# A change to a kernel

A Trainium2 kernel in raw Bass. Each change is traced through the code before it is run; then its result is given, and at the end why.

## The inputs

The reference program's inputs, by name, type and shape:

~~~text
L0_attn_x: float32 [8, 512, 256]
L0_attn_W_attn: float32 [256, 768]
L0_attn_b_attn: float32 [768]
L0_attn_W_proj: float32 [256, 256]
L0_attn_b_proj: float32 [256]
L0_attn_bias_table: float32 [32, 16]
L0_ffn_Wg: float32 [8, 256]
L0_ffn_W1: float32 [8, 512, 256]
L0_ffn_b1: float32 [8, 512]
L0_ffn_A1: float32 [8, 16, 256]
L0_ffn_B1: float32 [8, 512, 16]
L0_ffn_W2: float32 [8, 256, 512]
L0_ffn_b2: float32 [8, 256]
L0_ffn_A2: float32 [8, 16, 512]
L0_ffn_B2: float32 [8, 256, 16]
L0_ffn_W3: float32 [8, 512, 256]
L0_ffn_b3: float32 [8, 512]
L0_ffn_A3: float32 [8, 16, 256]
L0_ffn_B3: float32 [8, 512, 16]
L0_c: float32 [8, 256]
L0_wmod: float32 [256, 1536]
~~~

## The kernel

This version passes the check below. Parts that the changes do not touch are left out, as marked.

~~~python
from contextlib import ExitStack
import numpy as np
import concourse.bass as bass
from concourse import mybir
F32 = mybir.dt.float32
F32R = mybir.dt.float32r
I32 = mybir.dt.int32
U32 = mybir.dt.uint32
ALU = mybir.AluOpType
ACT = mybir.ActivationFunctionType
AX = mybir.AxisListType
P = 128
B, T, C = 8, 512, 256
H = 16
D = C // H
E, R, HID = 8, 16, 512
TT = T // P
KC = C // P
HK = HID // P
HH = H // 2
NBUCKET = 32
EPS = 1e-5
MASKED = -1e30
LIN = T + P - 1
# ... lines 25 to 30 stand in the diff
P_AT = {3: 0, 2: 512, 1: 896, 0: 1152}
TR_AT = {0: (0, 0), 1: (1, 0), 3: (1, 384), 2: (2, 0)}
PT_AT = {0: 0, 1: 512, 3: 896, 2: 1024}
TR_SLOT = [(0, 512), (512, 512), (1024, 256)]
NPROB = 1280
STEPS = H
# ... lines 37 to 42 left out
LONG = ["q", "k", "q1", "k1", "v0", "v1", "pr0", "pr1", "lg", "pos"]
# ... lines 44 to 47 left out
def step_tasks(kind, i, places=(AUX_MID, AUX_END)):
    names = [place[i] for place in places if i in place]
    if kind == "end":
# ... lines 51 to 53 left out
def reads_of(kind, i, place):
    here = step_tasks(kind, i, [(AUX_MID, AUX_END)[place]])
    before = step_tasks(kind, i, [AUX_MID]) if place else step_tasks(kind, i - 1, [AUX_END])
    return [t for t in before if t in LONG] + [t for t in here if t not in LONG]
def tasks(kind):
    return [t for i in range(STEPS) for t in step_tasks(kind, i)]
def start_turn(kind, b):
# ... lines 61 to 67 left out
    return pro + first + (B - 2) * loop + (last if kind == "end" else 0)
# ... lines 69 to 71 left out
def transposed_head(kind, b, i):
    if i >= LAG:
        return None if kind == "end" else (b, i - LAG)
    return None if kind == "first" else (b - 1, H - LAG + i)
def values_part(kind, b, i):
# ... lines 77 to 79 left out
    if (back and kind == "first") or (not back and kind == "end"):
        return None
    return b - back, g, part
def each_batch(eng, body):
    body("first", 0)
    with eng.Fori(1, B - 1) as b:
        body("loop", b)
    body("last", B - 1)
    body("end", B)
def constants():
    v = np.arange(LIN)
    dist = (T - P) + (P - 1) - v
    rp = np.maximum(dist, 0)
    max_exact = NBUCKET // 2
    large = max_exact + (np.log(np.maximum(rp, 1).astype(np.float32) / np.float32(max_exact))
                         / np.float32(np.log(128 / max_exact)) * np.float32(NBUCKET - max_exact)).astype(np.int32)
    bucket = np.where(rp < max_exact, rp, np.minimum(large, NBUCKET - 1))
    bucket = np.where(dist < 0, NBUCKET, bucket)
    onehot = np.zeros((NBUCKET + 1, LIN), np.float32)
    onehot[bucket, v] = 1.0
    return onehot
def setup(nc, sem, x, w_attn, b_qk, b_v, w_proj, b_proj, bias_table, onehot, wg, cT, wmod, mod_d, k):
    with ExitStack() as ctx:
        def sb(name, shape, dt=F32):
            return ctx.enter_context(nc.sbuf_tensor(name, shape, dt))
# ... lines 105 to 118 left out
        mod_ps = ctx.enter_context(nc.psum_tensor("mod_ps", [P, 512], F32))
        row_ps = ctx.enter_context(nc.psum_tensor("row_ps", [P, 2, 512], F32))
        bv_ps = ctx.enter_context(nc.psum_tensor("bv_ps", [P, 512], F32))
        loaded, masked, silu_done, line_made, rows_made, rows_step, rows_kept = (
            sem(n) for n in ("loaded", "masked", "silu_done", "line_made", "rows_made", "rows_step", "rows_kept"))
        mod_made, bv_made, scaled, ones_set, iotas, bp_step, g_signed, pad_cleared = (
            sem(n) for n in ("mod_made", "bv_made", "scaled", "ones_set", "iotas", "bp_step", "g_signed", "pad_cleared"))
        block = ctx.enter_context(nc.Block())
        x0_in, x0_step = sem("x0_in"), sem("x0_step")
# ... lines 128 to 130 left out
        def _(sp):
# ... lines 132 to 145 left out
            sp.dma_start(mod_d, mod_rows[:].rearrange("b n c -> b (n c)")).then_inc(rows_kept, 16)
            sp.wait_ge(rows_kept, 16)
        @block.tensor
        def _(pe):
# ... lines 150 to 155 left out
            for part in range(2):
                for m in range(KC):
                    col = (part * KC + m) * B
                    for kc in range(KC):
                        mm = pe.matmul(mod_ps[:, col:col + B], wmod_cols[:, kc, part * C + m * P:part * C + (m + 1) * P],
                                       k.sc[:, kc, :], start=(kc == 0), stop=(kc == KC - 1))
            mm.then_inc(mod_made, 1)
            for n in range(2):
                for kc in range(KC):
                    mm = pe.matmul(row_ps[0:B, n, :], k.sc[:, kc, :], wm_rows[:, kc, 2 * n:2 * n + 2, :].rearrange("p a n -> p (a n)"),
                                   start=(kc == 0), stop=(kc == KC - 1))
            mm.then_inc(rows_made, 1)
            for kc in range(KC):
                mm = pe.matmul(bv_ps[0:1, 0:C], bv_col[:, kc:kc + 1], k.wp[:, kc, :], start=(kc == 0), stop=(kc == KC - 1))
            mm.then_inc(bv_made, 1)
        @block.scalar
        def _(act):
# ... lines 173 to 177 left out
            nc.scalar.copy(k.line[:, 0:512], line_ps[0:H, 0, :])
            nc.scalar.copy(k.line[:, 512:LIN], line_ps[0:H, 1, 0:LIN - 512])
        @block.vector
        def _(dve):
# ... lines 182 to 206 left out
            for tt in range(TT):
                v.tensor_scalar(k.xin[:, tt, :], k.xin[:, tt, :], mv[:, tt, 0:1], rstd[:, tt, :], ALU.subtract, ALU.mult)
# ... lines 209 to 217 left out
            v.tensor_tensor(k.bp_parts[32:33, :], k.bp_row[:], k.bp_parts[0:1, :].bitcast(F32), ALU.subtract)
# ... lines 219 to 247 left out
def attention(nc, sem, x, line_d, qk_d, x1_d, rows_d, mod_d, k):
    with ExitStack() as ctx:
        def sb(name, shape, dt=F32):
            return ctx.enter_context(nc.sbuf_tensor(name, shape, dt))
# ... lines 252 to 271 left out
        rows = sb("rows", [P, TT, C + 2])
        h2 = rows[:, :, 0:C]
# ... lines 274 to 280 left out
        both = sb("both", [P, TT, E])
# ... lines 282 to 290 left out
        s_bank = [ctx.enter_context(nc.psum_tensor(f"s_bank{i}", [P, 512], F32)) for i in range(4)]
        t_bank = [ctx.enter_context(nc.psum_tensor(f"t_bank{i}", [P, 512], F32)) for i in range(2)]
        y_bank = ctx.enter_context(nc.psum_tensor("y_bank", [P, 512], F32))
        aux = ctx.enter_context(nc.psum_tensor("aux", [P, 512], F32))
        cleared = sem("cleared")
        x_in, xr_in, x1_kept, scattered, preset_in = (
            sem(n) for n in ("x_in", "xr_in", "x1_kept", "scattered", "preset_in"))
        bias_in = [sem(f"bias_in{i}") for i in range(4)]
        lines_out = [sem(f"lines_out{i}") for i in range(4)]
        scored, biased, exped, transposed = (sem(n) for n in ("scored", "biased", "exped", "transposed"))
        pt_dve, pt_act, pv_done, y_copied, y_recip = (sem(n) for n in ("pt_dve", "pt_act", "pv_done", "y_copied", "y_recip"))
        aux_ready, aux_free, hi_done = (sem(n) for n in ("aux_ready", "aux_free", "hi_done"))
        stored = [sem(f"stored{i}") for i in range(2)]
        stacked = [sem(f"stacked{i}") for i in range(2)]
        stats_done, mv_done, var_done, rstd_done, normed = (
            [sem(f"{n}{i}") for i in range(2)] for n in ("stats_done", "mv_done", "var_done", "rstd_done", "normed"))
        mod_b_set, x1_done, h2_scaled, h2_done, rows_named, rows_free = (
            sem(n) for n in ("mod_b_set", "x1_done", "h2_scaled", "h2_done", "rows_named", "rows_free"))
        top_done, idx_done, idxf_done, chosen_done, both_done, summed, carried, gap_done, exp_done, den_done, g1_done, g2_done = (
            sem(n) for n in ("top_done", "idx_done", "idxf_done", "chosen_done", "both_done", "summed", "carried",
                             "gap_done", "exp_done", "den_done", "g1_done", "g2_done"))
        weighed, slot_f_done, slot_done, kept = (sem(n) for n in ("weighed", "slot_f_done", "slot_done", "kept"))
        def nth_part(kind, b, name):
            return 1 if kind == "pro" else 2 * b + (2 if name[1:] else 3)
        def write_lines(eng, g):
            heads = slice(4 * g, 4 * g + 4)
            eng.dma_start(line_d[heads, :, 0:LIN], k.line[heads, :].unsqueeze(1).to_broadcast([4, P, LIN])).then_inc(lines_out[g], 16)
        def load_bias(eng, g):
            heads = slice(4 * g, 4 * g + 4)
            eng.wait_ge(lines_out[g], 16)
            skewed = line_d[heads].rearrange("h r u -> h (r u)")[:, P - 1:P - 1 + P * LIN].rearrange("h (p u) -> p h u", u=LIN)
            eng.dma_start(k.bias_w[:, heads, :], skewed[:, :, 0:T]).then_inc(bias_in[g], 16)
        block = ctx.enter_context(nc.Block())
        @block.sync
        def _(sp):
            def load_x(b):
                sp.dma_start(xin[:], x[b].rearrange("(t p) c -> p t c", p=P)).then_inc(x_in, 16)
            def stack(kind, b, name):
# ... lines 329 to 335 left out
                for hh in range(2):
                    for blk in range(4):
                        part = blk % 2 if i == 0 else blk // 2
                        rows = slice(64 * hh + D * blk, 64 * hh + D * (blk + 1))
                        src = d[part].rearrange("(r a d) t -> a d r t", a=2, d=D)[hh]
                        dst = (q_st[m][rows, hh:HH:2, :] if i == 0 else k_st[m][rows, :, :]).bitcast(F32)
                        sp.dma_start(dst, src).then_inc(stacked[i], 16)
            def load_residual(p):
                sp.wait_ge(rows_free, p + 1)
                sp.dma_start(h2, x[p].rearrange("(t p) c -> p t c", p=P)).then_inc(xr_in, 16)
                sp.dma_start(mod_row[:].rearrange("p n c -> p (n c)"),
                             mod_d[bass.ds(p, 1), 0:3 * C].partition_broadcast(P)).then_inc(xr_in, 16)
            def keep_x1(p):
                sp.wait_ge(x1_done, p + 1)
                sp.dma_start(x1_d[p].rearrange("(t p) c -> p t c", p=P), x1[:]).then_inc(x1_kept, 16)
# ... lines 351 to 373 left out
        def _(pe):
            def task(kind, b, name):
# ... lines 376 to 380 left out
                if name[:2] == "hT":
# ... lines 382 to 384 left out
                    for tt in range(TT):
                        mm = pe.transpose(aux[:, tt * P:(tt + 1) * P], xin[:, tt, kc * P:(kc + 1) * P], k.ident[:])
                elif name in ("q", "q1", "k", "k1"):
                    col = (C if name[0] == "k" else 0) + m * P
                    for kc in range(KC):
                        mm = pe.matmul(aux[:, :], k.wa[:, kc, col:col + P], h_t[:, kc, :], start=(kc == 0), stop=(kc == KC - 1))
                elif name in ("v0", "v1"):
                    col = 2 * C + m * P
                    for tt in range(TT):
                        for kc in range(KC):
                            mm = pe.matmul(aux[:, tt * P:(tt + 1) * P], h_t[:, kc, tt * P:(tt + 1) * P],
                                           k.wa[:, kc, col:col + P], start=(kc == 0), stop=(kc == KC - 1))
                elif name[:3] == "ytr":
                    pe.wait_ge(y_copied, 4 * bb + int(name[-1]) + 1)
                    for tt in range(TT):
                        mm = pe.transpose(aux[:, tt * P:(tt + 1) * P], y_un[:, tt * P:(tt + 1) * P], k.ident[:])
                elif name[:2] == "yT":
                    kc = int(name[-1])
                    for tt in range(TT):
                        mm = pe.transpose(aux[:, tt * P:(tt + 1) * P], y_tok[:, tt, kc * P:(kc + 1) * P], k.ident[:])
                elif name[:2] == "pr":
                    for u in range(2):
                        tt = 2 * int(name[-1]) + u
                        cols = slice(u * C, (u + 1) * C)
                        for kc in range(KC):
                            pe.matmul(aux[:, cols], y_t[:, kc, tt * P:(tt + 1) * P], k.wp[:, kc, :], start=(kc == 0), stop=False)
                        mm = pe.matmul(aux[:, cols], k.ones_r[:], k.bp_parts[:], start=False, stop=True)
                elif name[:3] == "h2T":
                    kc = int(name[-1])
                    pe.wait_ge(h2_done, bb + 1)
                    for tt in range(TT):
                        mm = pe.transpose(aux[:, tt * P:(tt + 1) * P], h2[:, tt, kc * P:(kc + 1) * P], k.ident[:])
                elif name == "lg":
                    for tt in range(TT):
                        for kc in range(KC):
                            mm = pe.matmul(aux[:, tt * E:(tt + 1) * E], h2_t[:, kc, tt * P:(tt + 1) * P], k.wg_sb[:, kc, :],
                                           start=(kc == 0), stop=(kc == KC - 1))
                elif name == "pos":
# ... lines 423 to 428 left out
                    mm = pe.matmul(aux[:, 0:TT * E], k.ones[:], k.carry[:].unsqueeze(1).to_broadcast([P, TT, E]),
                                   start=False, stop=True)
                mm.then_inc(aux_ready, 1)
            def scores(kind, b, h, slots):
                m, hl = h // HH, h % HH
                if hl == 0 and 0 in slots:
                    for i in range(2):
                        pe.wait_ge(stacked[i], 128 * (2 * b + m + 1))
                for j in TILE_ORDER:
                    slot, col = TILE_AT[j]
                    if slot not in slots:
                        continue
                    n = 3 * h + slot
                    if col == 0 and (kind != "first" or n >= 4):
                        pe.wait_ge(exped, 4 * H * b + 4 * ((n - 4) // 3) + EXPS_AFTER_SLOT[(n - 4) % 3])
                    w = (j + 1) * P
                    mm = pe.matmul(s_bank[n % 4][:, col:col + w], q_st[m][:, hl, j * P:(j + 1) * P],
                                   k_st[m][:, hl // 2, 0:w], start=True, stop=True)
                    if j != 2:
                        mm.then_inc(scored, 1)
            def transposes(kind, b, h, slots):
                if 0 in slots:
                    pe.wait_ge(exped, 4 * H * b + 4 * (h + 1))
                for slot in slots:
# ... lines 453 to 459 left out
                    for st in (s for s in (0, 1, 3, 2) if TR_AT[s][0] == slot):
                        for j in range(st, TT):
                            col = TR_AT[st][1] + (j - st) * P
                            src = P_AT[j] + st * P
                            mm = pe.transpose(t_bank[n % 2][:, col:col + P], probs[h % 4][:, src:src + P], k.ident[:])
                    mm.then_inc(transposed, 1)
            def values(kind, b, g, part):
# ... lines 467 to 472 left out
                for st in PV_PARTS[part]:
                    w = (TT - st) * P
                    for hq in range(4):
                        h = 4 * g + hq
                        mm = pe.matmul(y_bank[32 * hq:32 * hq + 32, st * P:T], v_sb[m][:, st, h % HH, :],
                                       probs_t[:, h % 8, PT_AT[st]:PT_AT[st] + w], start=(st == 0), stop=(st == TT - 1),
                                       skip_group_check=True)
                if part == len(PV_PARTS) - 1:
                    mm.then_inc(pv_done, 1)
            for name in AUX_PRO:
                task("pro", 0, name)
            scores("first", 0, 0, (0, 1))
            def body(kind, b):
                for i in range(STEPS):
                    turned, part = transposed_head(kind, b, i), values_part(kind, b, i)
                    after = ((kind, b, i + 1) if i + 1 < H else ("loop", b + 1, 0)) if kind != "end" else None
                    if kind == "last" and i + 1 == H:
                        after = None
                    if kind != "end":
# ... lines 492 to 501 stand in the diff
                        scores(*after, (1,))
                    if i + 1 < STEPS:
                        turned = transposed_head(kind, b, i + 1)
                    else:
                        turned = (b, H - LAG) if kind != "end" else None
# ... lines 507 to 510 left out
                    for name in step_tasks(kind, i, [AUX_END]):
                        task(kind, b, name)
            each_batch(pe, body)
        @block.scalar
        def _(act):
            def task(kind, b, name):
                turn = turn_of(kind, b, name)
                bb = 0 if kind == "pro" else b + 1 if name in AHEAD else b - 1 if name in POST else b
                if name == "pos":
                    act.wait_ge(gap_done, bb + 1)
                    nc.scalar.activation(gexp[:], gap[:], ACT.Exp).then_inc(exp_done, 1)
                if name not in ("hT0", "hT1", "q", "q1", "k", "k1", "v0", "v1", "yT0", "yT1", "h2T0", "h2T1"):
                    return
                act.wait_ge(aux_ready, turn + 1)
                m = 1 if name[1:] == "1" else 0
                if name[:2] == "hT":
                    kc = int(name[-1])
                    act.wait_ge(mod_b_set, bb + 1)
                    nc.scalar.activation(h_t[:, kc, :], aux[:, :], ACT.Identity, bias=mod_b[:, 0, kc:kc + 1],
                                         scale=mod_b[:, 1, kc:kc + 1]).then_inc(aux_free, 1)
                elif name[0] in "qk":
                    i = 0 if name[0] == "q" else 1
                    if kind != "pro":
                        act.wait_ge(stored[i], 32 * (nth_part(kind, b, name) - 1))
                    nc.scalar.activation(part_hi[i][:], aux[:, :], ACT.Identity, bias=k.bqk[:, 2 * i + m:2 * i + m + 1]
                                         ).then_inc(hi_done, 1)
                elif name[0] == "v":
                    if kind == "first":
                        act.wait_ge(cleared, 4)
                    nc.scalar.copy(v_sb[m][:, :, :, 0:D], aux[:, :].rearrange("p (t h d) -> p t h d", t=TT, d=D)
                                   ).then_inc(aux_free, 1)
                elif name[:2] == "yT":
                    nc.scalar.copy(y_t[:, int(name[-1]), :], aux[:, :]).then_inc(aux_free, 1)
                elif name[:3] == "h2T":
                    nc.scalar.copy(h2_t[:, int(name[-1]), :], aux[:, :]).then_inc(aux_free, 1)
            def exps(kind, b, i, slots):
                if 0 in slots and (kind != "first" or i >= 4):
                    act.wait_ge(transposed, 3 * H * b + 3 * (i - 3))
                for j in TILE_ORDER:
                    slot, col = TILE_AT[j]
                    if slot not in slots:
                        continue
                    w = (j + 1) * P
                    act.wait_ge(biased, 4 * H * b + 4 * i + EXPS_AFTER_SLOT[slot])
                    nc.scalar.activation(probs[i % 4][:, P_AT[j]:P_AT[j] + w], s_bank[(3 * i + slot) % 4][:, col:col + w],
                                         ACT.Exp, bias=neg_max[:, i % 4, j:j + 1], scale=-1.0).then_inc(exped, 1)
            def copy_transposed(kind, b, h):
# ... lines 558 to 560 left out
                nc.scalar.copy(probs_t[:, h % 8, 512:1024], t_bank[(3 * h + 1) % 2][:, :]).then_inc(pt_act, 1)
            def copy_sums(kind, b, i, p, g):
# ... lines 563 to 567 left out
                nc.scalar.copy(y_un[:, :], y_bank[:, :]).then_inc(y_copied, 1)
            for name in AUX_PRO:
                task("pro", 0, name)
            def body(kind, b):
                for i in range(STEPS):
                    turned, part = transposed_head(kind, b, i), values_part(kind, b, i - 1)
                    if kind == "first" and i in (1, 4, 8):
                        write_lines(act, (1, 4, 8).index(i) + 1)
                    if kind == "first" and i in (3, 6, 10):
                        load_bias(act, (3, 6, 10).index(i) + 1)
                    if kind == "first" and i == 12:
                        for e in range(E):
# ... lines 580 to 596 stand in the diff
            v = nc.vector
            def ln_stats(i, n, src, ready, value):
                dve.wait_ge(ready, value)
                dve.nop(nofuse=True)
                for tt in range(TT):
                    ins = v.bn_stats(stats[i][:, tt, :], src[:, tt, :])
# ... lines 603 to 608 left out
            def router_choice(p, turn):
# ... lines 610 to 621 left out
                v.tensor_tensor(gap[:], top8[:, :, 1], top8[:, :, 0], ALU.subtract).then_inc(gap_done, 1)
# ... lines 623 to 651 left out
            def task(kind, b, name):
                turn = turn_of(kind, b, name)
                bb = b - 1 if name in POST else b
                if name in ("hT0", "hT1", "v0", "v1", "yT0", "yT1", "h2T0", "h2T1"):
                    return
                m = 1 if name[1:] == "1" else 0
                if name in ("q", "q1", "k", "k1"):
                    i = 0 if name[0] == "q" else 1
                    dve.wait_ge(hi_done, 2 * nth_part(kind, b, name) - 1 + i)
                    v.scalar_tensor_tensor(out=part_lo[i][:], in0=aux[:, :], scalar=k.bqk[:, 2 * i + m:2 * i + m + 1],
                                           in1=part_hi[i][:].bitcast(F32), op0=ALU.add, op1=ALU.subtract).then_inc(aux_free, 1)
                    return
                dve.wait_ge(aux_ready, turn + 1)
                if name[:3] == "ytr":
                    g = int(name[-1])
                    ps = aux[:, :].rearrange("p (t h d) -> p t h d", t=TT, h=4)
                    v.reciprocal(recips[:], ps[:, :, :, D]).then_inc(y_recip, 1)
                    dve.wait_ge(y_recip, 4 * bb + g + 1)
                    v.tensor_tensor(y_tok[:, :, 4 * D * g:4 * D * (g + 1)].rearrange("p t (h d) -> p t h d", h=4),
                                    ps[:, :, :, 0:D], recips[:].unsqueeze(3).to_broadcast([P, TT, 4, D]), ALU.mult
                                    ).then_inc(aux_free, 1)
                elif name[:2] == "pr":
                    i = int(name[-1])
                    dve.wait_ge(x1_kept, 16 * (bb + 1))
                    dve.wait_ge(xr_in, 32 * (bb + 1))
                    v.tensor_tensor(x1[:, 2 * i:2 * i + 2, :], aux[:, :].rearrange("p (u c) -> p u c", u=2),
                                    mod_row[:, 0:1, :].to_broadcast([P, 2, C]), ALU.mult).then_inc(aux_free, 1)
                elif name == "lg":
                    router_choice(bb, turn)
                elif name == "pos":
                    router_slots(bb, turn)
# ... lines 683 to 686 left out
            for name in AUX_PRO:
                task("pro", 0, name)
            def last_rows():
                dve.wait_ge(rstd_done[1], B)
                for tt in range(TT):
                    ins = v.tensor_scalar(rows[:, tt, 0:C], x1[:, tt, :], mv[1][:, tt, 0:1], rstd[1][:, tt:tt + 1],
                                          ALU.subtract, ALU.mult)
# ... lines 694 to 710 left out
            def copy_transposed(kind, b, h, slot):
                if slot == 0 and (kind != "first" or h >= 8):
                    dve.wait_ge(pv_done, 4 * b + h // 4 - 1)
                at, w = TR_SLOT[slot]
                dve.wait_ge(transposed, 3 * H * b + 3 * h + slot + 1)
                v.tensor_copy(probs_t[:, h % 8, at:at + w], t_bank[(3 * h + slot) % 2][:, 0:w]).then_inc(pt_dve, 1)
            def body(kind, b):
                for i in range(STEPS):
# ... lines 719 to 721 left out
                    if kind != "end":
# ... lines 723 to 725 left out
                    if kind != "end":
# ... lines 727 to 729 left out
                    if i == 10 and kind != "first":
                        if kind == "end":
# ... lines 732 to 734 left out
                        if kind == "end":
                            last_rows()
                    if kind != "end":
                        add_bias(kind, b, i, (2,))
                    for name in reads_of(kind, i, 0):
                        task(kind, b, name)
                    if turned:
                        copy_transposed(kind, *turned, 2)
                    for name in reads_of(kind, i, 1):
                        task(kind, b, name)
            each_batch(dve, body)
        @block.gpsimd
        def _(pool):
# ... lines 748 to 755 left out
            def normalise(i, n, src, dst):
# ... lines 757 to 759 left out
                for tt in range(TT):
                    ins = g.tensor_scalar(dst[:, tt, :], src[:, tt, :], mv[i][:, tt, 0:1], rstd[i][:, tt:tt + 1],
                                          ALU.subtract, ALU.mult)
# ... lines 763 to 765 left out
            def after(kind, b):
                p = b - 1
                if kind == "end":
# ... lines 769 to 781 left out
                g.tensor_tensor(rows[:, :, C], rows[:, :, C], k.to_next[:], ALU.add)
# ... lines 783 to 785 left out
                g.tensor_copy(rows[:, :, C + 1], idxf[:, 0, :]).then_inc(rows_named, 1)
# ... lines 787 to 791 left out
                for n in range(2 * TT):
                    g.indirect_dma_start(rows_d, bass.IndirectOffsetOnAxis(ap=slot_b[:, n:n + 1].bitcast(U32), axis=0),
                                         rows[:, n % TT, :], None).then_inc(scattered, 16)
# ... lines 795 to 798 left out
            g.tensor_copy(rows[:, :, C], k.token[:])
            set_mod_b(0)
            def body(kind, b):
                if kind in ("first", "loop"):
                    pool.wait_ge(aux_free, start_turn(kind, b))
                    pool.nop(nofuse=True)
                    set_mod_b(b + 1)
                    normalise(0, b + 1, xin, xin)
# ... lines 807 to 821 stand in the diff
        second = sb("second", [P, 2])
        names = sb("names", [P, 2, 2])
        goal = sb("goal", [P, 2], I32)
        x_hi = sb("x_hi", [P, KC, FT], F32R)
        x_lo = sb("x_lo", [P, KC, FT], F32R)
        silu = sb("silu", [P, HK, FT])
# ... lines 828 to 831 left out
        cnt = sb("cnt", [P, E], I32)
        cnt_up = sb("cnt_up", [P, E], I32)
        cnt_sh = sb("cnt_sh", [P, E], I32)
        n_tiles = sb("n_tiles", [P, E], I32)
        h_bank = [ctx.enter_context(nc.psum_tensor(f"h_bank{i}", [P, 512], F32)) for i in range(4)]
        yb = [ctx.enter_context(nc.psum_tensor(f"yb{i}", [P, 512], F32)) for i in range(2)]
# ... lines 838 to 845 stand in the diff
        names_taken, second_done, goal_set = (sem(n) for n in ("names_taken", "second_done", "goal_set"))
        h_ready, silu_ready, h_read, g_hi_done, g_split, y_ready, y_read, y_kept, y_gone = (
            sem(n) for n in ("h_ready", "silu_ready", "h_read", "g_hi_done", "g_split", "y_ready", "y_read", "y_kept", "y_gone"))
        def tile_counts(eng):
            eng.wait_ge(cnt_done, 4)
            n, base = [], [0]
            for e in range(E):
# ... lines 853 to 870 stand in the diff
                sp.dma_start(rows_d[bass.ds(last + e * REGION, FT), :].rearrange("(u p) c -> p u c", p=P), k.padding[:]
                             ).then_inc(padded, 16)
            sp.wait_ge(padded, 16 * E)
            def load_rows(first_row, g):
                sp.wait_ge(turned, g + 1)
                sp.wait_ge(names_taken, g + 1)
                sp.dma_start(tile_in[:], rows_d[bass.ds(first_row, FT), :].rearrange("(u p) c -> p u c", p=P)
                             ).then_inc(rows_in, 16)
            load_rows(0, 0)
# ... lines 880 to 889 stand in the diff
            for e in range(E):
                if e:
                    load_rows(e * REGION, base[e])
# ... lines 893 to 898 stand in the diff
            sp.wait_ge(x1_in, 32 * B)
        @block.tensor
        def _(pe):
            pe.matmul(cnt_bank[:, 0:E], k.ones[:], k.carry[:], start=True, stop=True).then_inc(counted, 1)
            def fold(e, j):
                if e == 0:
                    bank = h_bank[j % 4]
                    if j >= 4:
                        pe.wait_ge(merged, j - 3)
# ... lines 908 to 925 stand in the diff
                    for kc in range(KC):
                        mm = pe.transpose(turn_bank[:, kc * FT + u * P:kc * FT + (u + 1) * P],
                                          tile_in[:, u, kc * P:(kc + 1) * P], k.ident[:])
                mm.then_inc(turned, 1)
            def tile(e, g, folds):
                hi, lo = w_hi[e % 2], w_lo[e % 2]
                pe.wait_ge(x_split, g + 1)
                for m in range(HK):
                    pe.wait_ge(h_read, 4 * g + (m + 1))
                    for which in range(2):
                        parts = [(kc, w, xs) for kc in range(KC) for w, xs in ((hi, x_hi), (hi, x_lo), (lo, x_hi))]
                        for q, (kc, w, xs) in enumerate(parts):
                            mm = pe.matmul(h_bank[m][:, which * FT:(which + 1) * FT], w[:, 2 * which + kc, m * P:(m + 1) * P],
                                           xs[:, kc, :], start=(q == 0), stop=(q == len(parts) - 1))
                    mm.then_inc(h_ready, 1)
# ... lines 941 to 945 left out
                for m in range(HK):
                    pe.wait_ge(g_split, 4 * g + (m + 1))
                    for u in range(2):
                        for q, (gs, w) in enumerate(((g_hi, hi), (g_lo, hi), (g_hi, lo))):
                            mm = pe.matmul(yb[u][:, 0:C], gs[:, m, u * P:(u + 1) * P],
                                           w[:, 4 + m // 2, (m % 2) * C:(m % 2 + 1) * C],
                                           start=(m == 0 and q == 0), stop=(m == HK - 1 and q == 2))
                    if m == HK - 1:
                        mm.then_inc(y_ready, 1)
# ... lines 955 to 963 left out
            for e in range(E):
                pe.wait_ge(split_done, e + 1)
                tile(e, base[e], e + 1 < E)
                with pe.Fori(1, n[e]) as i:
                    tile(e, base[e] + i, False)
        @block.scalar
        def _(act):
            n, base = tile_counts(act)
# ... lines 972 to 977 stand in the diff
            def tile(e, g, splits):
                for m in range(HK + 1):
                    if m < HK:
                        act.wait_ge(h_ready, 4 * g + (m + 1))
                        act.wait_ge(h_read, 4 * g + (m + 1))
                        nc.scalar.activation(silu[:, m, :], h_bank[m][:, 0:FT], ACT.Silu, bias=b13[:, 0, e, m:m + 1]
                                             ).then_inc(silu_ready, 1)
                    if m:
                        if m == 1:
                            act.wait_ge(y_ready, g + 1)
                        act.wait_ge(h_read, 4 * g + (m + 4))
                        nc.scalar.copy(g_hi[:, m - 1, :], g_full[:, m - 1, :]).then_inc(g_hi_done, 1)
                        if splits:
                            split_high(e + 1, m - 1)
                take_high(g + 1)
# ... lines 993 to 1001 stand in the diff
                with act.Fori(1, n[e]) as i:
                    tile(e, base[e] + i, False)
# ... lines 1004 to 1010 stand in the diff
            dve.wait_ge(cnt_done, 1)
            v.tensor_scalar(cnt_sh[:], cnt_up[:], FT.bit_length() - 1, None, ALU.logical_shift_right).then_inc(cnt_done, 1)
            dve.wait_ge(cnt_done, 2)
            v.tensor_scalar(n_tiles[:], cnt_sh[:], 2.0, None, ALU.max).then_inc(cnt_done, 1)
            dve.wait_ge(cnt_done, 3)
            dve.sem_inc(cnt_done, 1)
# ... lines 1017 to 1021 left out
            def merge(e, j):
                if j == 0:
                    dve.wait_ge(raw_in[e % 2], 16 * (e // 2 + 1))
                dve.wait_ge(folded, 6 * e + j + 1)
                bank = fold_bank if e else h_bank[j % 4]
                v.tensor_tensor(raw[e % 2][:, j, :], raw[e % 2][:, j, :], bank[:, :], ALU.add).then_inc(merged, 1)
            def take_low(g):
                dve.wait_ge(x_hi_done, g + 1)
                v.tensor_tensor(x_lo[:], turn_bank[:, :].rearrange("p (k t) -> p k t", k=KC), x_hi[:].bitcast(F32),
                                ALU.subtract).then_inc(x_split, 1)
# ... lines 1032 to 1034 left out
            def tile(e, g, merges):
                for m in range(HK + 1):
# ... lines 1037 to 1042 left out
                    if m:
                        dve.wait_ge(g_hi_done, 4 * g + m)
                        v.tensor_tensor(g_lo[:, m - 1, :], g_full[:, m - 1, :], g_hi[:, m - 1, :].bitcast(F32), ALU.subtract
# ... lines 1046 to 1054 left out
                take_names(g + 1)
                if merges:
                    merge(e + 1, 4)
                dve.wait_ge(y_ready, g + 2)
                for u in range(2):
                    ins = v.tensor_tensor(y_sb[:, u, :], yb[u][:, 0:C], b2_rows[:, e, :], ALU.add)
# ... lines 1061 to 1066 stand in the diff
                dve.wait_ge(split_hi, j + 1)
                ins = v.tensor_tensor(w_lo[0][:, j, :], raw[0][:, j, :], w_hi[0][:, j, :].bitcast(F32), ALU.subtract)
            ins.then_inc(split_done, 1)
            take_low(0)
            take_names(0)
            for e in range(E):
                tile(e, base[e], e + 1 < E)
                with dve.Fori(1, n[e]) as i:
                    tile(e, base[e] + i, False)
# ... lines 1076 to 1082 stand in the diff
                pool.wait_ge(y_read, t + 2)
                pool.nop(nofuse=True)
                for u in range(2):
                    g.indirect_dma_start(y_d, bass.IndirectOffsetOnAxis(ap=goal[:, u:u + 1].bitcast(U32), axis=0),
# ... lines 1087 to 1100 stand in the diff
    with ExitStack() as ctx:
        def sb(name, shape, dt=F32):
            return ctx.enter_context(nc.sbuf_tensor(name, shape, dt))
        y12 = [sb(f"y12_{i}", [P, 2, TT, C]) for i in range(4)]
        first = [sb(f"first{i}", [P, TT, C]) for i in range(2)]
        mixed = [sb(f"mixed{i}", [P, TT, C]) for i in range(2)]
        scaled = [sb(f"scaled_mix{i}", [P, TT, C]) for i in range(2)]
        res = [sb(f"res{i}", [P, TT, C]) for i in range(2)]
        y_in = [sem(f"y_in{i}") for i in range(4)]
        res_kept = [sem(f"res_kept{i}") for i in range(2)]
        weighted, mix_done, mix_scaled, res_done = (sem(n) for n in ("weighted", "mix_done", "mix_scaled", "res_done"))
        block = ctx.enter_context(nc.Block())
        @block.sync
        def _(sp):
            for b in range(B):
                if b >= 4:
                    sp.wait_ge(mix_done, b - 3)
                for n in range(2):
                    at = n * B * T + b * T
                    sp.dma_start(y12[b % 4][:, n, :, :], y_d[at:at + T, :].rearrange("(t p) c -> p t c", p=P)).then_inc(y_in[b % 4], 16)
# ... lines 1121 to 1139 left out
        def _(dve):
            v = nc.vector
            for b in range(B):
# ... lines 1143 to 1148 left out
                ins.then_inc(mix_done, 1)
                dve.wait_ge(mix_done, b + 1)
                v.tensor_tensor(scaled[i][:], mixed[i][:], k.gb_all[:, b:b + 1, :].to_broadcast([P, TT, C]), ALU.mult
                                ).then_inc(mix_scaled, 1)
                if b >= 2:
                    dve.wait_ge(res_kept[i], 16 * (b // 2))
# ... lines 1155 to 1161 stand in the diff
        def sem(name):
            return ctx.enter_context(nc.semaphore(name))
        def sb(inner, name, shape, dt=F32):
            return inner.enter_context(nc.sbuf_tensor(name, shape, dt))
        line_d = dram("line_d", [H, P, LIN + 1])
        qk_d = [[dram(f"qk_d{i}{m}", [2, P, T]) for m in range(2)] for i in range(2)]
        x1_d = dram("x1_d", [B, T, C])
        rows_d = dram("rows_d", [E * REGION, C + 2])
        y_d = dram("y_d", [3 * B * T + 2 * FT, C])
        mod_d = dram("mod_d", [B, 4 * C])
# ... lines 1172 to 1177 left out
        with ExitStack() as inner:
            k.before = sb(inner, "before", [P, P])
# ... lines 1180 to 1193 left out
            k.line = sb(inner, "line", [H, LIN])
            k.token = sb(inner, "token", [P, TT])
            k.to_next = sb(inner, "to_next", [P, TT])
            k.mod_c = sb(inner, "mod_c", [P, 2, KC, B])
            setup(nc, sem, x, w_attn, b_qk, b_v, w_proj, b_proj, bias_table, onehot, wg, cT, wmod, mod_d, k)
            attention(nc, sem, x, line_d, qk_d, x1_d, rows_d, mod_d, k)
# ... lines 1200 to 1206 stand in the diff
           L0_ffn_W3, L0_ffn_b3, L0_ffn_A3, L0_ffn_B3, L0_c, L0_wmod):
    from concourse import bacc
    from concourse.bass_utils import run_bass_kernel_spmd
    def t(a, *axes):
        return np.transpose(np.asarray(a), axes)
# ... lines 1212 to 1225 stand in the diff
            for name, a in arrays.items()}
    out = nc.dram_tensor("out_x", [B, T, C], F32, kind="ExternalOutput").ap()
    build(nc, out=out, **args)
    result = run_bass_kernel_spmd(nc, [arrays], core_ids=[0])
    return result.results[0]["out_x"]
~~~

## The check

Each version is built for the chip and then run in the instruction-level simulator with its race detector on. The run must end, and the outputs must be finite and agree with the reference within bounds. A version can fail by a data race, a semaphore race, a deadlock, NaN or inf, wrong values, a read of memory that it has not written, or a refusal by the build. The simulator fills memory that was never written with NaN and refuses most reads of bytes that still belong to an earlier tile.

## Change 1, to the kernel above

~~~diff
--- before.py
+++ after.py
@@ -25,6 +25,9 @@
 FT = 256
 REGION = B * T + 2 * FT
 BIG = 3e38
+LOWROWS = 3 * 32
+ACOLS = 2 * C + HID
+LOWCOLS = ACOLS + 2 * HID + C
 TILE_ORDER = [3, 2, 0, 1]
 TILE_AT = {3: (0, 0), 2: (1, 0), 0: (1, 384), 1: (2, 0)}
 EXPS_AFTER_SLOT = [1, 3, 4]
@@ -492,10 +495,10 @@
                         scores(kind, b, i, (2,))
                     if turned:
                         transposes(kind, *turned, (1,))
+                    if after:
+                        scores(*after, (0,))
                     for name in step_tasks(kind, i, [AUX_MID]):
                         task(kind, b, name)
-                    if after:
-                        scores(*after, (0,))
                     if turned:
                         transposes(kind, *turned, (2,))
                     if after:
@@ -580,17 +583,23 @@
                             act.dma_start(rows_d[e * REGION + FT:e * REGION + 2 * FT, :].rearrange("(u p) c -> p u c", p=P), k.preset[:]
                                          ).then_inc(preset_in, 16)
                     if kind != "end":
-                        exps(kind, b, i, (0, 1))
+                        exps(kind, b, i, (0,))
                     if turned:
                         copy_transposed(kind, *turned)
+                    if kind != "end":
+                        exps(kind, b, i, (1,))
                     if part and part[2] == len(PV_PARTS) - 1:
                         copy_sums(kind, b, i, *part[:2])
                     for name in reads_of(kind, i, 0):
                         task(kind, b, name)
+                    for name in reads_of(kind, i, 1):
+                        if name in LONG:
+                            task(kind, b, name)
                     if kind != "end":
                         exps(kind, b, i, (2,))
                     for name in reads_of(kind, i, 1):
-                        task(kind, b, name)
+                        if name not in LONG:
+                            task(kind, b, name)
             each_batch(act, body)
         @block.vector
         def _(dve):
@@ -807,15 +816,15 @@
                 if kind != "first":
                     after(kind, b)
             each_batch(pool, body)
-def experts(nc, sem, w_all, a_all, lb_all, b13_all, b2, rows_d, y_d, x1_d, mod_d, k):
+def experts(nc, sem, w_all, low_all, b13_all, b2, rows_d, y_d, x1_d, mod_d, k):
     with ExitStack() as ctx:
         def sb(name, shape, dt=F32):
             return ctx.enter_context(nc.sbuf_tensor(name, shape, dt))
         raw = [sb(f"raw{i}", [P, 6, HID]) for i in range(2)]
         w_hi = [sb(f"w_hi{i}", [P, 6, HID], F32R) for i in range(2)]
         w_lo = [sb(f"w_lo{i}", [P, 6, HID], F32R) for i in range(2)]
-        a_diag = sb("a_diag", [P, E, 2 * C + HID])
-        lb = sb("lb", [P, 2 * HID + C])
+        low_raw = [sb(f"low_raw{i}", [LOWROWS, LOWCOLS]) for i in range(2)]
+        low_parts = [sb(f"low_parts{i}", [LOWROWS, LOWCOLS], F32R) for i in range(2)]
         b13 = sb("b13", [P, 2, E, HK])
         b2_rows = sb("b2_rows", [P, E, C])
         tile_in = sb("tile_in", [P, 2, C + 2])
@@ -838,8 +847,9 @@
         turn_bank = ctx.enter_context(nc.psum_tensor("turn_bank", [P, 512], F32))
         fold_bank = ctx.enter_context(nc.psum_tensor("fold_bank", [P, 512], F32))
         cnt_bank = fold_bank
-        biases_in, x1_in, first_in, lora_in, diag_clear, rest_clear, counted, cnt_read, cnt_done, padded = (
-            sem(n) for n in ("biases_in", "x1_in", "first_in", "lora_in", "diag_clear", "rest_clear", "counted", "cnt_read", "cnt_done", "padded"))
+        biases_in, x1_in, low_high_done, low_a_done, low_done, counted, cnt_read, cnt_done, padded = (
+            sem(n) for n in ("biases_in", "x1_in", "low_high_done", "low_a_done", "low_done", "counted", "cnt_read", "cnt_done", "padded"))
+        low_in = [sem(f"low_in{i}") for i in range(2)]
         raw_in = [sem(f"raw_in{i}") for i in range(2)]
         folded, merged, split_hi, split_done = (sem(n) for n in ("folded", "merged", "split_hi", "split_done"))
         rows_in, turned, x_hi_done, x_split = (sem(n) for n in ("rows_in", "turned", "x_hi_done", "x_split"))
@@ -853,18 +863,24 @@
                 n.append(eng.value_load(n_tiles[0:1, e:e + 1], min_val=1, max_val=B * T // FT))
                 base.append(eng.snap(base[-1] + n[-1]))
             return n, base
+        def low_low(eng, ops, e):
+            eng.wait_ge(low_high_done, e + 1)
+            at = (slice(64, 64 + R), slice(0, ACOLS))
+            ops.tensor_tensor(low_parts[e % 2][at], low_raw[e % 2][at], low_parts[e % 2][at].bitcast(F32), ALU.subtract
+                              ).then_inc(low_a_done, 1)
+            eng.wait_ge(low_a_done, e + 1)
+            at = (slice(32, 32 + R), slice(ACOLS, LOWCOLS))
+            ops.tensor_tensor(low_parts[e % 2][at], low_raw[e % 2][at], low_parts[e % 2][at].bitcast(F32), ALU.subtract
+                              ).then_inc(low_done, 1)
         block = ctx.enter_context(nc.Block())
         @block.sync
         def _(sp):
             def load_weights(e):
                 sp.dma_start(raw[e % 2][:], w_all[e]).then_inc(raw_in[e % 2], 16)
             def load_low(e):
-                rows = slice(R * e, R * (e + 1))
-                sp.dma_start(a_diag[rows, e, :], a_all[rows, :]).then_inc(lora_in if e else first_in, 16)
+                sp.dma_start(low_raw[e % 2][:], low_all[e]).then_inc(low_in[e % 2], 16)
+            load_low(0)
             load_weights(0)
-            sp.dma_start(lb[:], lb_all).then_inc(first_in, 16)
-            sp.wait_ge(diag_clear, 1)
-            load_low(0)
             n, base = tile_counts(sp)
             for e in range(E):
                 last = sp.value_load(cnt[0:1, e:e + 1], min_val=0, max_val=B * T)
@@ -880,10 +896,8 @@
             sp.dma_start(b13[:], b13_all).then_inc(biases_in, 16)
             sp.dma_start(b2_rows[:], b2.rearrange("e c -> (e c)").partition_broadcast(P).rearrange("p (e c) -> p e c", e=E)
                          ).then_inc(biases_in, 16)
+            load_low(1)
             load_weights(1)
-            sp.wait_ge(rest_clear, 1)
-            for e in range(1, E):
-                load_low(e)
             for b in range(B):
                 sp.dma_start(k.x1_all[:, b, :, :], x1_d[b].rearrange("(t p) c -> p t c", p=P)).then_inc(x1_in, 16)
                 sp.dma_start(k.gb_all[:, b, :], mod_d[b:b + 1, 3 * C:4 * C].partition_broadcast(P)).then_inc(x1_in, 16)
@@ -893,6 +907,8 @@
                 if e + 2 < E:
                     sp.wait_ge(split_done, e + 1)
                     load_weights(e + 2)
+                    sp.wait_ge(low_done, e + 1)
+                    load_low(e + 2)
                 with sp.Fori(1, n[e]) as i:
                     load_rows(i * FT + e * REGION, base[e] + i)
             load_rows(0, base[E])
@@ -908,18 +924,17 @@
                 else:
                     bank = fold_bank
                     pe.wait_ge(merged, 6 * e + j)
-                if e == 0 and j == 0:
-                    pe.wait_ge(first_in, 32)
-                if e == 1 and j == 0:
-                    pe.wait_ge(lora_in, 16 * (E - 1))
+                if j == 0:
+                    pe.wait_ge(low_done, e + 1)
+                low = low_parts[e % 2]
                 if j < 4:
-                    mm = pe.matmul(bank[:, :], a_diag[:, e, j * P:(j + 1) * P], lb[:, (j // 2) * HID:(j // 2 + 1) * HID],
+                    mm = pe.matmul(bank[:, :], low[:, j * P:(j + 1) * P], low[:, ACOLS + (j // 2) * HID:ACOLS + (j // 2 + 1) * HID],
                                    start=True, stop=True)
                 else:
                     for u in range(2):
                         mc = 2 * (j - 4) + u
-                        mm = pe.matmul(bank[:, u * C:(u + 1) * C], a_diag[:, e, 2 * C + mc * P:2 * C + (mc + 1) * P],
-                                       lb[:, 2 * HID:2 * HID + C], start=True, stop=True)
+                        mm = pe.matmul(bank[:, u * C:(u + 1) * C], low[:, 2 * C + mc * P:2 * C + (mc + 1) * P],
+                                       low[:, ACOLS + 2 * HID:ACOLS + 2 * HID + C], start=True, stop=True)
                 mm.then_inc(folded, 1)
             def turn():
                 for u in range(2):
@@ -972,6 +987,11 @@
             def split_high(e, j):
                 act.wait_ge(merged, 6 * e + j + 1)
                 nc.scalar.copy(w_hi[e % 2][:, j, :], raw[e % 2][:, j, :]).then_inc(split_hi, 1)
+            def low_high(e):
+                act.wait_ge(low_in[e % 2], 16 * (e // 2 + 1))
+                if e >= 2:
+                    act.wait_ge(folded, 6 * (e - 1))
+                nc.scalar.copy(low_parts[e % 2][:], low_raw[e % 2][:]).then_inc(low_high_done, 1)
             def take_high(g):
                 act.wait_ge(turned, g + 2)
                 nc.scalar.copy(x_hi[:], turn_bank[:, :].rearrange("p (k t) -> p k t", k=KC)).then_inc(x_hi_done, 1)
@@ -993,9 +1013,13 @@
                 if splits:
                     split_high(e + 1, 4)
                     split_high(e + 1, 5)
+                    if e + 2 < E:
+                        low_high(e + 2)
+            low_high(0)
             for j in range(6):
                 split_high(0, j)
             take_high(0)
+            low_high(1)
             act.wait_ge(biases_in, 32)
             for e in range(E):
                 tile(e, base[e], e + 1 < E)
@@ -1004,7 +1028,6 @@
         @block.vector
         def _(dve):
             v = nc.vector
-            v.memset(a_diag[:, 0, :], 0.0).then_inc(diag_clear, 1)
             dve.wait_ge(counted, 1)
             v.tensor_copy(cnt[:], cnt_bank[:, 0:E])
             v.tensor_scalar(cnt_up[:], cnt_bank[:, 0:E], float(FT - 1), None, ALU.add).then_inc(cnt_done, 1)
@@ -1061,6 +1084,7 @@
                 ins.then_inc(y_read, 1)
                 if merges:
                     merge(e + 1, 5)
+            low_low(dve, v, 0)
             for j in range(6):
                 merge(0, j)
             for j in range(6):
@@ -1076,7 +1100,6 @@
         @block.gpsimd
         def _(pool):
             g = nc.gpsimd
-            g.memset(a_diag[:, 1:E, :], 0.0).then_inc(rest_clear, 1)
             n, base = tile_counts(pool)
             def scatter(t):
                 pool.wait_ge(goal_set, t + 1)
@@ -1087,14 +1110,19 @@
                                          y_sb[:, u, :], None).then_inc(y_kept, 16)
                 pool.wait_ge(y_kept, 32 * t + 32)
                 pool.sem_inc(y_gone, 1)
+            low_low(pool, g, 1)
             for e in range(E):
                 scatter(base[e])
                 if e + 1 < E:
                     i = (e + 1) % 2
+                    pool.wait_ge(low_done, e + 2)
                     for j in range(6):
                         pool.wait_ge(split_hi, 6 * (e + 1) + j + 1)
                         ins = g.tensor_tensor(w_lo[i][:, j, :], raw[i][:, j, :], w_hi[i][:, j, :].bitcast(F32), ALU.subtract)
                     ins.then_inc(split_done, 1)
+                if e + 2 < E:
+                    pool.wait_ge(split_done, e + 2)
+                    low_low(pool, g, e + 2)
                 with pool.Fori(1, n[e]) as i:
                     scatter(base[e] + i)
 def combine(nc, sem, y_d, out, k):
@@ -1155,7 +1183,7 @@
                 dve.wait_ge(mix_scaled, b + 1)
                 v.tensor_tensor(res[i][:], scaled[i][:], k.x1_all[:, b, :, :], ALU.add).then_inc(res_done, 1)
 def build(nc, x, w_attn, b_qk, b_v, w_proj, b_proj, bias_table, onehot, wg, cT, wmod,
-          w_all, a_all, lb_all, b13_all, b2, out):
+          w_all, low_all, b13_all, b2, out):
     with ExitStack() as ctx:
         def dram(name, shape, dt=F32):
             return nc.dram_tensor(name, shape, dt, kind="Internal").ap()
@@ -1200,7 +1228,7 @@
         with ExitStack() as inner:
             k.x1_all = sb(inner, "x1_all", [P, B, TT, C])
             k.gb_all = sb(inner, "gb_all", [P, B, C])
-            experts(nc, sem, w_all, a_all, lb_all, b13_all, b2, rows_d, y_d, x1_d, mod_d, k)
+            experts(nc, sem, w_all, low_all, b13_all, b2, rows_d, y_d, x1_d, mod_d, k)
             combine(nc, sem, y_d, out, k)
 def kernel(L0_attn_x, L0_attn_W_attn, L0_attn_b_attn, L0_attn_W_proj, L0_attn_b_proj, L0_attn_bias_table,
            L0_ffn_Wg, L0_ffn_W1, L0_ffn_b1, L0_ffn_A1, L0_ffn_B1, L0_ffn_W2, L0_ffn_b2, L0_ffn_A2, L0_ffn_B2,
@@ -1212,14 +1240,17 @@
     w_in = np.stack([t(L0_ffn_W1, 0, 2, 1), t(L0_ffn_W3, 0, 2, 1)], 1).reshape(E, 2 * KC, P, HID)
     w_out = t(L0_ffn_W2, 0, 2, 1).reshape(E, 2, 2, P, C).transpose(0, 1, 3, 2, 4).reshape(E, 2, P, 2 * C)
     w_all = np.concatenate([w_in, w_out], 1).transpose(0, 2, 1, 3)
-    a_all = np.concatenate([np.reshape(a, (E * R, -1)) for a in (L0_ffn_A1, L0_ffn_A3, L0_ffn_A2)], 1)
-    lb_all = np.concatenate([t(a, 0, 2, 1).reshape(E * R, -1) for a in (L0_ffn_B1, L0_ffn_B3, L0_ffn_B2)], 1)
+    low = np.concatenate([np.asarray(a) for a in (L0_ffn_A1, L0_ffn_A3, L0_ffn_A2)]
+                         + [t(a, 0, 2, 1) for a in (L0_ffn_B1, L0_ffn_B3, L0_ffn_B2)], 2)
+    low_all = np.zeros((E, 3, LOWROWS // 3, LOWCOLS), low.dtype)
+    low_all[:, :, 0:R, :] = low[:, None]
+    low_all = low_all.reshape(E, LOWROWS, LOWCOLS)
     b13_all = np.stack([L0_ffn_b1, L0_ffn_b3]).reshape(2, E, HK, P).transpose(3, 0, 1, 2)
     arrays = dict(
         x=L0_attn_x, w_attn=L0_attn_W_attn, b_qk=L0_attn_b_attn[:2 * C], b_v=L0_attn_b_attn[2 * C:],
         w_proj=L0_attn_W_proj, b_proj=L0_attn_b_proj, bias_table=L0_attn_bias_table, onehot=constants(),
         wg=t(L0_ffn_Wg, 1, 0), cT=t(L0_c, 1, 0), wmod=L0_wmod,
-        w_all=w_all, a_all=a_all, lb_all=lb_all, b13_all=b13_all, b2=L0_ffn_b2)
+        w_all=w_all, low_all=low_all, b13_all=b13_all, b2=L0_ffn_b2)
     arrays = {f"in_{name}": np.ascontiguousarray(a) for name, a in arrays.items()}
     nc = bacc.Bacc("TRN2", target_bir_lowering=False, num_devices=1)
     args = {name[3:]: nc.dram_tensor(name, a.shape, mybir.dt.from_np(a.dtype), kind="ExternalInput").ap()
~~~

### Trace

1. Inventory, in the diff's order.
 - Constants: LOWROWS=96, ACOLS=2*256+512=1024, LOWCOLS=1024+1024+256=2304.
 - PE attention: `scores(*after, (0,))` moves ahead of the AUX_MID tasks.
 - ACT attention: `exps` splits into slots 0 and 1 around `copy_transposed`; LONG names of `reads_of(kind, i, 1)` move ahead of slot 2.
 - Experts: `a_diag`, `lb` go; `low_raw`, `low_parts` (two each) come; four semaphores go, three plus `low_in[2]` come.
 - `low_low` on DVE (e=0) and Pool (e>=1); `low_high` on ACT; `load_low` on SP; `fold` reads `low_parts`; both memsets go.
 - Host: `low_all` [8,96,2304] replaces `a_all`, `lb_all`.

2. PE move, bank reuse. Slot 0 of head i+1 has n=3i+3, and waits for n-4=3i-1, head i-1 slot 2. At i=4: n=15, `exped` >= 4*3+4=16, the last exp of head 3. ACT emits that in step 3. Does ACT's step 3 now depend on PE work after this point? Slot 2 there follows LONG AUX_MID(3), issued by PE in step 3. PE is already in step 4, so no cycle. `n % 4` and the threshold travel with the call, and the order of `scored` increments is unchanged.

3. PE move, head changes. At i=7 and i=15 the moved call waits `stacked[i]` >= 128*(2*b+m+1), now ahead of that step's AUX_MID. Could the needed q/k part be that AUX_MID itself? The placement table is left out. A q or k in AUX_MID(7) is read by DVE in `reads_of(kind, i, 1)`, behind `copy_transposed(kind, *turned, 2)`. PE issues that slot's transposes after the `scores` call in the old order too. Such a placement would already have locked up, with turned set at steps 7 and 15. So the part comes from AUX_END(6) or earlier; DVE reads it in `reads_of(kind, 7, 0)` with no need of AUX_MID(7) if that is also the LONG one, since `before` tasks come first in the list. SP's exact queue order (351-373) is left out; a foreign wait ahead of the stack cannot be excluded from the page.

4. ACT split. Increments of `exped` remain tile 3, then tiles 2 and 0, then tile 1, giving 1, 3, 4 as EXPS_AFTER_SLOT says. The `transposed` wait stands with slot 0, and slots 1 and 2 follow on the same queue. `copy_transposed` between them waits for slot 1 of turned, which PE issues after `scores(kind, b, i, (2,))`. That call needs n-4=3i-2, head i-1 slot 1, already past. Slot 2 of `transposes` waits on no exp of step i slot 1. Nothing circles.

5. ACT LONG tasks before slot 2. Take q in AUX_MID(i): ACT waits `aux_ready`; PE's task needs aux freed from AUX_END(i-1), read by ACT in `reads_of(i-1, 1)` or by DVE after `add_bias(.., (2,))`. That needs only scores slot 2, issued at the step's start. Neither requires `exps(i, (2,))`. The `stored` wait refers to the preceding q part, half a batch earlier. "pos" waits `gap_done` from `router_choice`, a DVE task of an earlier aux turn. "v" writes `v_sb` after `aux_ready`, behind PE's earlier `values`; the Trainium skill's TensorE page says matmuls complete in program order. PE's next dependence on head i slot 2 is a `scores` call for slot 0 of head i+2, in step i+1, after AUX_MID(i). No wait is inverted.

6. Low-rank arithmetic. `low_all` holds A and B at rows 0-15, 32-47, 64-79, zeros between. After `low_high` all 96 rows are rounded. `low_low` replaces rows 64-79 columns 0:1024 by A's remainder, and rows 32-47 columns 1024:2304 by B's remainder. The contraction gives Ahi*Bhi + Ahi*Blo + Alo*Bhi. Are bands swapped? Row 32 keeps Ahi and has Blo; row 64 has Alo and Bhi. Only lo*lo is lost.

7. Indices. j=0,1 use A1 and B columns 1024:1536; j=2,3 use A3 and 1536:2048; j=4,5 use 512+mc*128, mc 0..3, to 1024, with B2 at 2048:2304. The host concatenates A1, A3, A2, then transposed B1, B3, B2 on axis 2: 256+256+512+512+512+256=2304. Broadcasting `low[:, None]` [8,1,16,2304] into [8,3,16,2304] is right.

8. Legality. Both matmul operands are F32R, start at partition 0, K=96, N=512 or 256, one bank each. The remainder ops start all three operands at 64, then all at 32, so the differing-quadrant hazard of the VectorE page does not arise. Pool touches no PSUM. Every row 0-95 is written by DMA and ACT before use. Space: out 32768+5120=37888 bytes, in 4*9216=36864, so it shrinks.

9. Start-up. SP issues `load_low(0)` ahead of `tile_counts`. ACT `low_high(0)` waits `low_in[0]`>=16, gives `low_high_done`=1. DVE `low_low(0)` gives `low_a_done`=1, `low_done`=1, before its merges. PE fold(0,0) waits 1. ACT splits after merges 1..6, then `take_high(0)`, then `low_high(1)`, whose data comes from `load_low(1)`, sent without a wait. Pool `low_low(1)` waits `low_high_done`>=2, gives 2 and 2.

10. Can Pool's increment meet DVE's wait on `low_a_done` or PE's on `low_done`? `low_high_done`=2 follows `split_high(0, 5)`, which follows merged, folded, and PE's `low_done`>=1. So Pool's increments are strictly later. Afterwards Pool alone increments.

11. Reuse, middle trip e=2. `load_low(2)` waits `low_done`>=1: low_raw[0] has been read by DVE and, through `low_high_done`, by ACT. It raises `low_in[0]` to 32 = 16*(2//2+1). `low_high(2)` waits `folded`>=6: expert 0's six folds have read low_parts[0]. `low_low(2)` waits 3 and gives `low_done`=3; fold(2,0) waits 3. Last: e=7 waits `low_in[1]`>=64 (loads 1,3,5,7), `folded`>=36, experts 0-5.

12. Cycles around Pool. At e=0 Pool does scatter(0), w_lo[1], waits its own `split_done`>=2, then waits `low_high_done`>=3. ACT reaches it after `take_high(1)` and `split_high(1, 5)`. `take_high(1)` needs the second tile's rows, which SP issues after `split_done`>=1 and `low_done`>=1, both met at start-up. DVE's `merge(1, 5)` follows `y_read`, which does not need a later scatter. At e=6 and 7 none of the new load calls run. Removed `diag_clear`, `rest_clear`, `first_in`, `lora_in` have their printed waits removed too.

13. Weighing. No fault has turned up. The riskiest new access is ACT's overwrite of `low_parts[e % 2]` against PE's folds, closed by `act.wait_ge(folded, 6 * (e - 1))`. The remaining doubt is the earlier `stacked` wait beside SP lines left out. The forecast is that the version passes.

Verdict before the run: it passes the check (chance of passing: 88 in 100).

### Result

The version failed with a data race.

~~~text
RaceCondition: Serialization hazard (Pool instruction with Q7 core 0 reading SBUF partitions 32-47 then Pool instruction with Q7 core 2 reading SBUF partitions 32-47): the earlier instruction is Pool instruction #229 and engine Pool is only synchronized with Pool instructions through #228 when the current instruction issues; two Q7 cores both reading, or both writing, the same 16 SBUF partitions at the same time can corrupt data and hang the Pool engine (seen on trn2 hardware). Make the Pool engine wait for the earlier instruction's completion before it issues the current one.
Earlier instruction:
I-9096 :  PL TensorTensor wait:S[low_a_done]>=3 out=[dt.float32r@low_parts0_set+74752:[[2304, 16], [1, 1280]]] in=[dt.float32@low_raw0_set+74752:[[2304, 16], [1, 1280]], dt.float32@low_parts0_set+74752:[[2304, 16], [1, 1280]]] op=AluOpType.subtract  update:S[low_done]++1
Current instruction:
I-9111 :  PL DMACopy out=[dt.float32@y_d_set:[[256, 12800], [1, 256]]] in=[dt.float32@y_sb_set:[[512, 128], [1, 256]], dt.uint32@goal_set:[[2, 128], [1, 1]], R[Pool_last_index_9109]] queue=qPoolDynamic mode=Copy oob_is_err=True cce_op=AluOpType.bypass single_packet=False ant_dge_precooked=False  update:S[y_kept]+=16
~~~

## Trying a fix

The earlier instruction waits `low_a_done`>=3, so it is the second subtraction of `low_low(pool, g, 2)`, called at e=0. Its operands start at partition 32 and cover 16 partitions; Q7 cores count from the start partition, so core 0 reads 32-47. The DMACopy is in `scatter(base[0] + i)`; it reads 128 partitions of `goal`, with core 2 on 32-47. Pool is synchronized only through #228, while the subtraction is #229. The waits on `goal_set` and `y_read` need no fold of expert 2. The added `low_low(pool, g, e + 2)`, ending without a wait, set this off. A repair can wait for `low_done` before the next Pool instruction. The helper's end covers every call, including `low_low(pool, g, 1)` before the first scatter; `wait_ge(low_done, e + 2)` stands only before `w_lo`.

~~~diff
--- before.py
+++ after.py
@@ -873,4 +873,5 @@
             ops.tensor_tensor(low_parts[e % 2][at], low_raw[e % 2][at], low_parts[e % 2][at].bitcast(F32), ALU.subtract
                               ).then_inc(low_done, 1)
+            eng.wait_ge(low_done, e + 1)
         block = ctx.enter_context(nc.Block())
         @block.sync
~~~

Each helper call raises `low_done` to e+1 and now waits for that count, so core 0 has finished before a scatter or `w_lo` instruction issues. The first subtraction is already closed by `low_a_done`, and `split_done` guards entry. The wait needs only the same engine's preceding instruction, so no cycle arises. DVE's wait for 1 precedes its merges, and Pool's increment to 2 comes after them. A later fault hidden by this one is the remaining risk, which is modest. Chance of passing: 88 in 100.

The patched version passed the check.

The run confirms that `eng.wait_ge(low_done, e + 1)` at the end of `low_low` closes the hazard and adds no deadlock; the patched version was not run on a chip. The patch cures the fault. It gives up the overlap of Pool's second subtraction with its next instruction. For `low_low(dve, v, 0)` it adds no needed order, since `merge(0, 0)` already waits for a fold that follows `low_done`. No other printed place needs mending.

## Why change 1 failed

The deciding rule is the message's: two Q7 cores must not both read, or both write, the same 16 SBUF partitions at once. Its basis is on the Trainium skill's GPSIMD page: consecutive Pool instructions are no barrier between cores.

Before the change, the printed Pool work in `experts`, namely the memset of `a_diag`, the `w_lo` subtractions and the scatters, all started at partition 0, so each core kept to its own 16 partitions.

A chip would be at risk too: the message records corruption and a Pool hang for this overlap on trn2. The failing version was not run on one.

The trace in hindsight. Step 12's statements about cycles hold, but it passed over the fault. It followed Pool through `scatter(0)`, `w_lo[1]`, `split_done` and the wait `low_high_done` >= 3, asking only about cycles. It never asked which cores were still busy when the following scatter issued. Step 8 checked that the remainder operands start at 64 and at 32, but only against the VectorE quadrant hazard, and for Pool only that no PSUM is touched. Step 10 examined the `low_done` increments without asking whether Pool itself waits for them before its next instruction. Step 13 was therefore wrong to name ACT's overwrite of `low_parts` as the riskiest new access and to leave only the `stacked` wait in doubt.

The printed code showed the gap: `low_low` ends in `.then_inc(low_done, 1)`, the loop `scatter(base[e] + i)` follows, and `pool.wait_ge(low_done, e + 2)` comes only in the next expert's iteration.

The first call, `low_low(pool, g, 1)`, is likely ordered before the DMAs of `scatter(base[0])` indirectly, with some DVE lines left out: `y_read` >= 2 follows `merge(1, 4)`, hence `folded` >= 11 and PE's wait for `low_done` >= 2. The call for expert 2 has no such chain to the loop's scatters. The patched version passed, so no second fault showed.

To carry over. When Pool instructions with different start partitions can follow one another, map the Q7 cores of each compute instruction from its start and compare it with the Pool instructions before and after it from which no completion wait separates it, indirect DMAs included.
